# A change to a kernel

A Trainium2 kernel in raw Bass. Each change is traced through the code before it is run; then its result is given, and at the end why.

## The inputs

From the reference program:

~~~python
kernel_name = 'mk_seq_postln_d2_jaxref_r4_d88a14'
~~~

The reference program's inputs, by name, type and shape:

~~~text
L0_attn_x: float32 [4, 2048, 256]
L0_attn_Wq: float32 [256, 256]
L0_attn_bq: float32 [256]
L0_attn_Wk: float32 [256, 256]
L0_attn_bk: float32 [256]
L0_attn_Wv: float32 [256, 256]
L0_attn_bv: float32 [256]
L0_attn_Wo: float32 [256, 256]
L0_attn_bo: float32 [256]
L0_attn_orf: float32 [64, 16]
L0_ffn_w_gate: float32 [704, 256]
L0_ffn_w_up: float32 [704, 256]
L0_ffn_w_down: float32 [256, 704]
L1_attn_wq: float32 [256, 256]
L1_attn_wk_a: float32 [64, 256]
L1_attn_wk_b: float32 [256, 64]
L1_attn_wv_a: float32 [64, 256]
L1_attn_wv_b: float32 [256, 64]
L1_attn_wo: float32 [256, 256]
L1_ffn_w_router: float32 [256, 8]
L1_ffn_wi: float32 [8, 256, 1024]
L1_ffn_wo: float32 [8, 1024, 256]
~~~

## The kernel

This version passes the check below. Parts that the changes do not touch are left out, as marked.

~~~python
from contextlib import ExitStack
import numpy as np
import concourse.bass as bass
from concourse import mybir
F32 = mybir.dt.float32
BF16 = mybir.dt.bfloat16
I32 = mybir.dt.int32
U32 = mybir.dt.uint32
ALU = mybir.AluOpType
ACT = mybir.ActivationFunctionType
AX = mybir.AxisListType.X
P = 128
NT = 64
D = 256
CH = 16
EPS_LN = 1e-5
MAGIC = 1.5 * 2.0 ** 22
SLOTS = 2560
CAP = 160
ORDER = "MVMSSMBSMS"
class Done:
    def __init__(self, sem=None, value=None):
        self.sem, self.value, self.needed = sem, value, False
class Queue:
    def __init__(self, sem):
        self.sem, self.items = sem, []
    def do(self, fn):
        d = Done(self.sem)
        self.items.append((fn, d))
        return d
    def wait(self, *dones):
        for d in dones:
            if d is not None:
                d.needed = True
                self.items.append((None, d))
    def number(self):
        n = 0
        for fn, d in self.items:
            if fn is not None and d.needed and d.sem is self.sem:
                n += 1
                d.value = n
    def emit(self, eng):
        seen = {}
        for fn, d in self.items:
            if fn is None:
                if seen.get(id(d.sem), 0) < d.value:
                    eng.wait_ge(d.sem, d.value)
                    seen[id(d.sem)] = d.value
            else:
                ins = fn(eng)
                if d.sem is not self.sem:
                    ins.then_inc(d.sem, 16)
                elif d.needed:
                    ins.then_inc(d.sem, 1)
class Dmas:
    def __init__(self, queue, sems):
        self.queue, self.sems, self.n, self.last = queue, sems, 0, [None] * len(sems)
    def start(self, fn):
        i = self.n % len(self.sems)
        self.n += 1
        v = 16
        if self.last[i] is not None:
            self.queue.wait(self.last[i])
            v = self.last[i].value + 16
        d = Done(self.sems[i], v)
        self.queue.items.append((fn, d))
        self.last[i] = d
        return d
    def drain(self):
        self.queue.wait(*self.last)
def build(nc, t):
    with ExitStack() as ctx:
        program(nc, t, ctx)
def program(nc, t, ctx):
    def sb(name, shape, dt=F32):
        return ctx.enter_context(nc.sbuf_tensor(name, shape, dt))
    def sem(name):
        return ctx.enter_context(nc.semaphore(name))
    def dram(name, shape, dt=F32):
        return nc.dram_tensor(name, shape, dt, kind="Internal").ap()
    PE, AC, VE, PO, SP = (Queue(sem(n)) for n in ("s_pe", "s_act", "s_dve", "s_pool", "s_sp"))
    dma = Dmas(SP, [sem(f"s_d{i}") for i in range(24)])
    pdma = Dmas(PO, [sem(f"s_g{i}") for i in range(16)])
    ps = ctx.enter_context(nc.psum_tensor("ps", [P, 4096], F32))
    bank = lambda i, n=1: ps[:, 512 * i:512 * (i + n)]
# ... lines 86 to 91 left out
    ARENA = 52200
    arena = sb("arena", [P, ARENA])
    X = arena[:, 0:NT * D].rearrange("p (a b) -> p a b", a=NT)
    L = sb("L", [P, 64, 8])[:, :, :]
    top = [NT * D]
    def take(shape, dt=F32):
        n = int(np.prod(shape[1:]))
        w = n if dt in (F32, I32, U32) else (n + 1) // 2
        w = (w + 7) // 8 * 8
        v = arena[:, top[0]:top[0] + w]
        top[0] += w
        assert top[0] <= ARENA, top[0]
        if dt != F32:
            v = v.bitcast(dt)
        v = v[:, 0:n]
        if len(shape) == 3:
            v = v.rearrange("p (a b) -> p a b", a=shape[1])
        elif len(shape) == 4:
            v = v.rearrange("p (a b c) -> p a b c", a=shape[1], b=shape[2])
        elif len(shape) == 5:
            v = v.rearrange("p (a b c d) -> p a b c d", a=shape[1], b=shape[2], c=shape[3])
        return v
    def load(dst, src):
        return dma.start(lambda e: e.dma_start(dst, src))
    def copy(q, dst, src):
        if q is AC:
            return AC.do(lambda e: e.activation(dst, src, ACT.Copy))
        return q.do(lambda e: e.tensor_copy(dst, src))
    def mm(out, a, b, start=True, stop=True, skip=False):
        return PE.do(lambda e: e.matmul(out, a, b, start=start, stop=stop, skip_group_check=skip))
    def tr(out, a, n=P):
        return PE.do(lambda e: e.transpose(out, a, ident[0:n, 0:n]))
    def tt(q, out, a, b, op):
        return q.do(lambda e: e.tensor_tensor(out, a, b, op))
    def ts(q, out, a, s1, s2, op0, op1=None):
        if op1 is None:
            return q.do(lambda e: e.tensor_scalar(out, a, s1, None, op0))
        return q.do(lambda e: e.tensor_scalar(out, a, s1, s2, op0, op1))
    def stt(out, a, s, b, op0, op1):
        return VE.do(lambda e: e.scalar_tensor_tensor(out=out, in0=a, scalar=s, in1=b, op0=op0, op1=op1))
    def red(out, a, op, **k):
        return VE.do(lambda e: e.tensor_reduce(out, a, AX, op, **k))
    def act(out, a, f, bias=0.0, scale=1.0):
        return AC.do(lambda e: e.activation(out, a, f, bias=bias, scale=scale))
# ... lines 136 to 138 left out
    ln_n = [0]
    def norm_stats(v, written):
        i = ln_n[0] % 8
        ln_n[0] += 1
        VE.wait(*written)
        for j in range(4):
            src = v[:, j, :]
            dst = stat[:, i, j, :]
            s = VE.do(lambda e, src=src, dst=dst: e.bn_stats(dst, src))
        VE.wait(s)
        for j in range(4):
            dst, src = mv[:, i, j, :], stat[:, i, j, :]
            a = VE.do(lambda e, src=src, dst=dst: e.bn_aggr(dst, src))
        PO.wait(a, ready["nhalf"])
        vp = ts(PO, vpe[:, i, :], mv[:, i, :, 1], EPS_LN, None, ALU.add)
        PO.wait(vp)
        r = tt(PO, rstd[:, i, :], vpe[:, i, :], nhalf[:, :], ALU.pow)
        return i, r
    def norm_apply(v, i, r, q=None):
        q = q or VE
        q.wait(r)
        d = []
        for j in range(4):
            dst = v[:, j, :]
            m, s = mv[:, i, j, 0:1], rstd[:, i, j:j + 1]
            d.append(q.do(lambda e, dst=dst, m=m, s=s: e.tensor_scalar(dst, dst, m, s, ALU.subtract, ALU.mult)))
        return d
    def quant(x, n, sc, rs, xn, c, done, split=True):
        b = n // 16
        blk = lambda v: v.rearrange("p (b k) -> p b k", k=16)
        wide = lambda v: v.unsqueeze(2).to_broadcast([P, b, 16])
        VE.wait(*done)
        d = red(rs, blk(x), ALU.max, apply_absolute_value=True)
        VE.wait(d)
        d = ts(VE, sc, rs, 1.0 / 6.0, 1e-12, ALU.mult, ALU.max)
        VE.wait(d)
        d = VE.do(lambda e: e.reciprocal(rs, sc))
        VE.wait(d)
        d = ts(VE, rs, rs, 1.0 - 2.0 ** -24, None, ALU.mult)
        VE.wait(d)
        d = tt(VE, blk(xn), blk(x), wide(rs), ALU.mult)
        VE.wait(d)
        d = ts(VE, c.bitcast(I32), xn.bitcast(I32), 0x7F800000, None, ALU.bitwise_and)
        VE.wait(d)
        d = ts(VE, c, c, 1.0, MAGIC, ALU.max, ALU.mult)
        q = PO if split else VE
        q.wait(d)
        d = tt(q, xn, xn, c, ALU.add)
        q.wait(d)
        d = tt(q, xn, xn, c, ALU.subtract)
        def rescale(q):
            q.wait(d)
            return tt(q, blk(xn), blk(xn), wide(sc), ALU.mult)
        return rescale
# ... lines 193 to 196 left out
    bfree = [[] for _ in range(8)]
# ... lines 198 to 200 left out
    def weights():
        zero = VE.do(lambda e: e.memset(W, 0.0))
        last = q = None
        for name, dst in (("wg", wgT), ("wu", wuT), ("wd", wdT)):
            SP.wait(zero if name == "wg" else q)
            if name == "wd":
                d = [load(W[:, 0:1408].rearrange("p (a b) -> p a b", a=2), t["wd"].rearrange("(a p) b -> p a b", p=P))]
# ... lines 208 to 231 left out
    WT = {n: take([P, 2, 256]) for n in "qkvo"}
# ... lines 233 to 256 left out
    def fetch(C, buf, free):
        SP.wait(*free)
        return load(buf.rearrange("p a b -> p (a b)"), t["xT"][C, :, :])
    wl, bl = {}, {}
# ... lines 261 to 266 left out
    z = VE.do(lambda e: e.memset(Wblk, 0.0))
    SP.wait(z)
    ol = [load(Wblk[16 * h:16 * h + 16, 64 * h:64 * h + 64], t["orfT"]) for h in range(8)]
    VE.wait(*ol)
# ... lines 271 to 282 left out
    def residual(C):
        x = load(X[:, 4 * C:4 * C + 4, :], t["x"][512 * C:512 * C + 512, :].rearrange("(a p) d -> p a d", p=P))
        PO.wait(x, bl["o"])
        v = X[:, 4 * C:4 * C + 4, :]
        xo[C] = tt(PO, v, v, bvo["o"].unsqueeze(1).to_broadcast([P, 4, D]), ALU.add)
# ... lines 288 to 294 left out
    def keys(b):
        pend = None
        def products(f, i, j, pd, vd, first):
            PE.wait(pd, vd)
            if first:
                PE.wait(*bfree[3])
            for G in range(4):
                for k in range(4):
                    h = 8 * (G // 2) + 2 * k + G % 2
                    d = mm(bank(3)[32 * k:32 * k + 32, 64 * G:64 * G + 64], va[i][:, j, h, :], phi[f][:, 64 * h:64 * h + 64],
                           first and G == 0, False, True)
            fr["phi"][f] = [d]
            return d
        for c in range(4):
            C = 4 * b + c
# ... lines 310 to 369 left out
        bfree[3] = [a]
# ... lines 371 to 382 left out
        bfree[0] = [kvd[b]]
        yield
    def queries(b):
        V, Dn = kvV[b % 2], kvD[b % 2]
        stats = None
        for c in range(4):
            C = 4 * b + c
# ... lines 390 to 423 left out
            for ht in range(2):
# ... lines 425 to 443 left out
                VE.wait(d, *fr["rB"])
                r = VE.do(lambda e: e.reciprocal(rB, bank(7)))
                bfree[7] = [r]
                PE.wait(*bfree[4])
# ... lines 448 to 460 left out
            for g in range(2):
                bb = (7, 4)[g]
                PE.wait(at, wl["o"], *bfree[bb])
                for j in range(2):
                    for k in range(2):
                        T = 2 * g + j
                        d = mm(bank(bb)[:, 256 * j:256 * j + 256], aT[i][:, k, T * P:(T + 1) * P], WT["o"][:, k, :], k == 0, k == 1)
                VE.wait(d, xo[C])
                v = X[:, 4 * C + 2 * g:4 * C + 2 * g + 2, :]
                wr.append(tt(VE, v, bank(bb).rearrange("p (a b) -> p a b", a=2), v, ALU.add))
                bfree[bb] = [wr[-1]]
                yield
            fr["aT"][i] = [d]
            xv = X[:, 4 * C:4 * C + 4, :]
            stats = (xv, *norm_stats(xv, wr))
        yield
        final0[C] = norm_apply(*stats)
    def together(*gens):
        gens = list(gens)
        while gens:
            for g in list(gens):
                if next(g, gens) is gens:
                    gens.remove(g)
    for C in range(8):
        residual(C)
    xqd = [fetch(0, xq_[0], []), fetch(1, xq_[1], [])]
    together(keys(0), weights())
    SP.wait(ready["w4_turned"])
    for C in range(8, CH):
        residual(C)
    for b in range(4):
        together(queries(b), *([keys(b + 1)] if b < 3 else []))
    top[0] = mark0
    s0 = [PE.items[-1][1], final0[-1][-1]]
    NB = 4
    xq = [take([P, 256]) for _ in range(NB)]
    xc = [take([P, 256]) for _ in range(NB)]
    xs = [[take([P, 16]) for _ in range(2)] for _ in range(NB)]
    xqT = [take([P, 2, P]) for _ in range(2)]
    sg = [take([P, 704]) for _ in range(2)]
    hh = [take([P, 704]) for _ in range(NB)]
    hn = [take([P, 704]) for _ in range(NB)]
    hc = [take([P, 704]) for _ in range(NB)]
    hs = [[take([P, 44]) for _ in range(2)] for _ in range(NB)]
    hT = [take([P, 6, P]) for _ in range(2)]
    for q in (AC, VE, PO, PE):
        q.wait(*s0)
    xq_free, hn_free = [[] for _ in range(NB)], [[] for _ in range(NB)]
    xqT_free, hT_free = [[], []], [[], []]
    sg_free = [[], []]
    done1 = {}
    def quant_x(T):
        i = T % NB
        return quant(X[:, T, :], 256, xs[i][0], xs[i][1], xq[i], xc[i], final0[T // 4] + xq_free[i])(PO)
    def turn_x(T, xd):
        i, b = T % NB, T % 2
        PE.wait(xd, *bfree[6])
        for k in range(2):
            d = tr(bank(6)[:, k * P:(k + 1) * P], xq[i][:, k * P:(k + 1) * P])
        xq_free[i] = [d]
        AC.wait(d, *xqT_free[b])
        a = copy(AC, xqT[b], bank(6)[:, 0:256].rearrange("p (a b) -> p a b", a=2))
        bfree[6] = [a]
        return a
    def up(T, a):
        i, b = T % NB, T % 2
        PE.wait(a, ready["w4"])
        for w, b0 in ((wgT, 0), (wuT, 2)):
            PE.wait(*bfree[b0], *bfree[b0 + 1])
            for k in range(2):
                for n in range(2):
                    d = mm(bank(b0 + n)[:, 0:352], xqT[b][:, k, :], w[:, k, n * 352:(n + 1) * 352], k == 0, k == 1)
            if b0 == 0:
                AC.wait(d, *sg_free[b])
                v = bank(0, 2).rearrange("p (a b) -> p a b", a=2)[:, :, 0:352]
                s = act(sg[b].rearrange("p (a b) -> p a b", a=2), v, ACT.Silu)
                bfree[0] = bfree[1] = [s]
        xqT_free[b] = [d]
        VE.wait(s, d, *hn_free[i])
        v = bank(2, 2).rearrange("p (a b) -> p a b", a=2)[:, :, 0:352]
        h = tt(VE, hh[i].rearrange("p (a b) -> p a b", a=2), v, sg[b].rearrange("p (a b) -> p a b", a=2), ALU.mult)
        bfree[2] = bfree[3] = [h]
        sg_free[b] = [h]
        return h
    def quant_h(T, hd):
        i = T % NB
        return quant(hh[i], 704, hs[i][0], hs[i][1], hn[i], hc[i], [hd])
    def turn_h(T, qd):
        i, b = T % NB, T % 2
        PE.wait(qd, *bfree[4], *bfree[5])
        for g in range(2):
            for k in range(3):
                kk = 3 * g + k
                n = 64 if kk == 5 else P
                d = PE.do(lambda e, g=g, k=k, kk=kk, n=n: e.transpose(bank(4 + g)[0:n, k * P:(k + 1) * P],
                                                                     hn[i][:, kk * P:kk * P + n], ident[:, :]))
            if g == 0:
                AC.wait(d, *hT_free[b])
                a = copy(AC, hT[b][:, 0:3, :].rearrange("p a b -> p (a b)"), bank(4)[:, 0:384])
                bfree[4] = [a]
            else:
                AC.wait(d)
                a1 = copy(AC, hT[b][:, 3:5, :].rearrange("p a b -> p (a b)"), bank(5)[:, 0:256])
                a2 = copy(AC, hT[b][0:64, 5, :], bank(5)[0:64, 256:384])
                bfree[5] = [a2]
        hn_free[i] = [d]
        return a, a1, a2
    def down(T, turned):
        b = T % 2
        PE.wait(*turned, *bfree[7])
        for k in range(6):
            n = 64 if k == 5 else P
            d = mm(bank(7)[:, 0:256], hT[b][0:n, k, :], wdT[0:n, k, :], k == 0, k == 5)
        hT_free[b] = [d]
        VE.wait(d)
        w = tt(VE, X[:, T, :], bank(7)[:, 0:256], X[:, T, :], ALU.add)
        bfree[7] = [w]
        return w
    final1 = []
    stored1 = []
    x1d = dram("x1d", (8192, D))
    xds = {0: quant_x(0), 1: quant_x(1)}
    hds, qds, wrs_ = {}, {}, {}
    late = []
    def settle(T0, xv, st):
        f = norm_apply(xv, *st)
        SP.wait(*f)
        stored1.append(load(x1d[P * T0:P * T0 + 512, :].rearrange("(a p) d -> p a d", p=P), xv))
        final1.append(f)
    xts, hts = {0: turn_x(0, xds[0])}, {}
    for T in range(NT + 3):
        if 0 <= T - 1 < NT:
            qds[T - 1] = quant_h(T - 1, hds[T - 1])
        if T + 2 < NT:
            xds[T + 2] = quant_x(T + 2)
        if 0 <= T - 2 < NT:
            qds[T - 2] = qds[T - 2](VE)
        if T + 1 < NT:
            xts[T + 1] = turn_x(T + 1, xds[T + 1])
        if 0 <= T - 3:
            hts[T - 3] = turn_h(T - 3, qds[T - 3])
        if T < NT:
            hds[T] = up(T, xts[T])
        if 0 <= T - 3:
            wrs_[T - 3] = down(T - 3, hts[T - 3])
            if (T - 3) % 4 == 3:
                T0 = T - 6
                xv = X[:, T0:T0 + 4, :]
                late.append((T0, xv, norm_stats(xv, [wrs_[T0 + k] for k in range(4)])))
            elif late:
                settle(*late.pop())
    settle(*late.pop())
    top[0] = 0
    s1 = [PE.items[-1][1], final1[-1][-1], bfree[4][0], bfree[0][0]]
    for q in (AC, VE, PO, PE, SP):
        q.wait(*s1, *stored1)
    x2d = dram("x2d", (8192, D))
    qd = dram("qd", (4, 6, 256, 2048), BF16)
    kd = dram("kd", (4, 6, 256, 2048), BF16)
    vdr = dram("vdr", (4, 16, 4, P, P))
    wqR = take([P, 2, 256])
    wkaT = take([P, 2, P])
    wkR = take([P, 256])
    wvb = take([P, 256])
    wo1 = take([P, 2, 256])
    wr8 = take([P, 2, 8])
    sel = take([P, 68])
    QS = take([P, 8, 2048], BF16)
    KS = take([P, 8, 2048], BF16)
    QM = take([P, 4, 2048], BF16)
    KM = take([P, 4, 2048], BF16)
    VA = [take([P, 16, 128]) for _ in range(2)]
    vst = [take([P, 16, 32]) for _ in range(2)]
    Pb = [take([P, 512]) for _ in range(8)]
    mx4s = [take([P, 64, 4]) for _ in range(2)]
    mxr = take([P, 64])
    mrow = take([P, 2, P], BF16)
    mres = take([P, P])
    Ob = take([P, 512])
    den = take([P, 16])
    at2s = [take([P, 16, 256]) for _ in range(2)]
    xc2 = take([P, 4, 256])
    x2T = take([P, 2, 512])
    lat = take([P, 512])
    parts = take([P, 3, 2, 512], BF16)
    pres = take([P, 2, 512])
    eb = take([P, 4, 256])
    aT2 = take([P, 2, P])
    rT2 = take([P, 2, P])
    rot = eb[:, 0, :].rearrange("p (a b) -> p a b", a=2)
    wq1 = eb[:, 1:3, :]
    wkb = eb[:, 3, 0:128].rearrange("p (a b) -> p a b", a=2)
    l1 = [load(eb[:, 0, :], t["rot"]), load(wq1.rearrange("p a b -> p (a b)"), t["wq1"]),
          load(eb[:, 3, 0:128], t["wkb"])]
    l2 = [load(wkaT.rearrange("p a b -> p (a b)"), t["wkvaT"]), load(wvb[64:128, :], t["wvbT"]),
          load(wo1.rearrange("p a b -> p (a b)"), t["wo1T"]), load(sel, t["sel"]),
          load(wr8.rearrange("p a b -> p (a b)"), t["wr"])]
    PE.wait(*l1)
    for k in range(2):
        for o in range(2):
            d = mm(bank(0)[:, 256 * k + P * o:256 * k + P * o + P], wq1[:, o, k * P:(k + 1) * P], rot[:, o, :])
    for o in range(2):
        dk_ = mm(bank(1)[0:64, P * o:P * o + P], wkb[:, o, :], rot[:, o, :])
    AC.wait(d)
    wq_d = copy(AC, wqR.rearrange("p a b -> p (a b)"), bank(0))
    AC.wait(dk_)
    wk_d = copy(AC, wkR[0:64, :], bank(1)[0:64, 0:256])
    bfree = [[wq_d], [wk_d]] + [[] for _ in range(6)]
    vst_free = [[VE.do(lambda e, v=v: e.memset(v, 1.0))] for v in vst]
    ones_d = VE.do(lambda e: e.memset(KS[96:98, :, :], 1.0))
    PBF = [[] for _ in range(8)]
    slot_free = [[] for _ in range(8)]
    final2, stored2 = [], []
    VA_free = [[], []]
    mrow_free, Ob_free, at2_free = [], [], [[], []]
    nu = [0]
    pf = {"xc": [], "x2": [], "lat": [], "parts": [], "pres": [], "eb": [dk_, d], "aT": [], "rT": []}
    prepared = {}
    def prep(b, bks):
        st, n = [], 0
        def nb():
            nonlocal n
            n += 1
            bb = bks[n % len(bks)]
            PE.wait(*bfree[bb])
            return bb
        for c in range(4):
            C = 4 * b + c
            SP.wait(*pf["xc"])
            xd = load(xc2, x1d[512 * C:512 * C + 512, :].rearrange("(a p) d -> p a d", p=P))
            yield
            PE.wait(xd)
            for k in range(2):
                bb = nb()
                for j in range(4):
                    d = tr(bank(bb)[:, j * P:(j + 1) * P], xc2[:, j, k * P:(k + 1) * P])
                AC.wait(d, *pf["x2"])
                e = copy(AC, x2T[:, k, :], bank(bb))
                bfree[bb] = [e]
                yield
            pf["xc"] = [d]
            PE.wait(e, *l2)
            bb = nb()
            for k in range(2):
                d = mm(bank(bb), wkaT[:, k, :], x2T[:, k, :], k == 0, k == 1)
            AC.wait(d, *pf["lat"])
            la = copy(AC, lat, bank(bb))
            bfree[bb] = [la]
            yield
            for w, dr in (("q", qd), ("k", kd)):
                PO.wait(*pf["parts"])
                rs = []
                for ht in range(2):
                    PE.wait(wq_d, wk_d)
                    bb = nb()
                    if w == "q":
                        for k in range(2):
                            d = mm(bank(bb), wqR[:, k, ht * P:(ht + 1) * P], x2T[:, k, :], k == 0, k == 1)
                        pf["x2"] = [d]
                    else:
                        PE.wait(la)
                        d = mm(bank(bb), wkR[0:64, ht * P:(ht + 1) * P], lat[0:64, :])
                    AC.wait(d, *pf["pres"])
                    a = copy(AC, pres[:, ht, :], bank(bb))
                    bfree[bb] = [a]
                    rs.append(a)
                    yield
                PO.wait(*rs)
                l = copy(PO, parts[:, 0, :, :], pres)
                PO.wait(l)
                l = tt(PO, pres, pres, parts[:, 0, :, :], ALU.subtract)
                PO.wait(l)
                l = copy(PO, parts[:, 1, :, :], pres)
                PO.wait(l)
                l = tt(PO, parts[:, 2, :, :], pres, parts[:, 1, :, :], ALU.subtract)
                pf["pres"] = [l]
                SP.wait(l)
                pf["parts"] = []
                for n_, i in enumerate((0, 1, 0, 1, 2, 0) if w == "q" else (0, 0, 1, 1, 0, 2)):
                    dst = dr[b, n_, :, 512 * c:512 * c + 512].rearrange("(a p) t -> p a t", p=P)
                    pf["parts"].append(load(dst, parts[:, i, :, :]))
                st += pf["parts"]
                yield
            for j in range(4):
                PE.wait(la)
                bb = nb()
                d = mm(bank(bb)[:, 0:256], lat[64:128, j * P:(j + 1) * P], wvb[64:128, :])
                AC.wait(d, *vst_free[j % 2])
                v = copy(AC, vst[j % 2][:, :, 0:16], bank(bb)[:, 0:256].rearrange("p (a b) -> p a b", a=16))
                bfree[bb] = [v]
                SP.wait(v)
                vst_free[j % 2] = [load(vdr[b, 4 * c + j].rearrange("g p c -> p g c"),
                                        vst[j % 2].rearrange("p (g a) b -> p g (a b)", g=4))]
                st += vst_free[j % 2]
                yield
            pf["lat"] = [d]
        prepared[b] = st
    groups = [(b, g) for b in range(4) for g in range(4)]
    def fetch_group(n):
        b, g = groups[n]
        SP.wait(*prepared[b])
        ld = []
        for i in range(4):
            h = 4 * g + i
            s = 4 * (n % 2) + i
            SP.wait(*slot_free[s])
            ld += [load(QS[0:96, s, :], qd[b, :, 16 * h:16 * h + 16, :]),
                   load(KS[0:96, s, :], kd[b, :, 16 * h:16 * h + 16, :])]
        SP.wait(*VA_free[n % 2])
        ld.append(load(VA[n % 2], vdr[b, :, g].rearrange("k p c -> p k c")))
        return ld
    def fetch_max(n, i, free):
        b, g = groups[n]
        h = 4 * g + i
        SP.wait(*prepared[b], *free)
        return [load(m[r:r + 64, i, :], dr[b, 0:4, 16 * h:16 * h + 16, :])
                for m, dr in ((QM, qd), (KM, kd)) for r in (0, 64)]
    rows = {}
    mtile = [0]
    def maxima():
        nonlocal mrow_free
        lds = [fetch_max(0, i, []) for i in range(4)]
        mx_free = [[], []]
        for n in range(16):
            mx4 = mx4s[n % 2]
            for i in range(4):
                PE.wait(*lds[i])
                for qt in range(16):
                    for kc in range(4):
                        bb = 5 + mtile[0] % 3
                        mtile[0] += 1
                        r = slice(64 * (kc % 2), 64 * (kc % 2) + 64)
                        PE.wait(*bfree[bb])
                        d = mm(bank(bb), QM[r, i, qt * P:(qt + 1) * P], KM[r, i, kc * 512:(kc + 1) * 512])
                        VE.wait(d, *mx_free[n % 2])
                        m = red(mx4[:, i * 16 + qt, kc:kc + 1], bank(bb), ALU.max)
                        bfree[bb] = [m]
                        yield
                if n < 15:
                    while groups[n + 1][0] not in prepared:
                        background()
                    lds[i] = fetch_max(n + 1, i, [d])
            VE.wait(m)
            m = red(mxr, mx4, ALU.max, negate=True)
            mx_free[n % 2] = [m]
            yield
            PE.wait(m, *bfree[4])
            d = tr(bank(4)[0:64, 0:P], mxr)
            AC.wait(d, *mrow_free)
            a = copy(AC, mrow[0:64, 0, :], bank(4)[0:64, 0:P])
            VE.wait(a)
            r = tt(VE, mres[0:64, :], bank(4)[0:64, 0:P], mrow[0:64, 0, :], ALU.subtract)
            bfree[4] = [r]
            PO.wait(r)
            m = copy(PO, mrow[0:64, 1, :], mres[0:64, :])
            SP.wait(m)
            out = []
            for i in range(4):
                s = 4 * (n % 2) + i
                SP.wait(*slot_free[s])
                for k in range(2):
                    out.append(load(QS[96 + k:97 + k, s, :], mrow[16 * i:16 * i + 16, k, :]))
            mrow_free = list(out)
            rows[n] = out
    def finish(b, w):
        at2 = at2s[b % 2]
        for q4 in range(4):
            T0 = 16 * b + 4 * q4
            SP.wait(*pf["eb"])
            ed = load(eb, x1d[P * T0:P * T0 + 512, :].rearrange("(a p) d -> p a d", p=P))
            wr = []
            for j in range(4):
                T = 4 * q4 + j
                PE.wait(w, *bfree[4])
                for k in range(2):
                    d = tr(bank(4)[:, k * P:(k + 1) * P], at2[:, T, k * P:(k + 1) * P])
                AC.wait(d, *pf["aT"])
                a = copy(AC, aT2.rearrange("p a b -> p (a b)"), bank(4)[:, 0:256])
                bfree[4] = [a]
                at2_free[b % 2] = [d]
                yield
                PE.wait(a, *bfree[4])
                for k in range(2):
                    d = mm(bank(4)[:, 0:256], aT2[:, k, :], wo1[:, k, :], k == 0, k == 1)
                pf["aT"] = [d]
                VE.wait(d, ed)
                wr.append(tt(VE, eb[:, j, :], bank(4)[:, 0:256], eb[:, j, :], ALU.add))
                bfree[4] = [wr[-1]]
                yield
            st = norm_stats(eb, wr)
            yield
            yield
            f = norm_apply(eb, *st)
            final2.append(f)
            SP.wait(*f)
            sd = load(x2d[P * T0:P * T0 + 512, :].rearrange("(a p) d -> p a d", p=P), eb)
            stored2.append(sd)
            yield
            for j in range(4):
                PE.wait(*f, *bfree[4])
                for k in range(2):
                    d = tr(bank(4)[:, k * P:(k + 1) * P], eb[:, j, k * P:(k + 1) * P])
                AC.wait(d, *pf["rT"])
                a = copy(AC, rT2.rearrange("p a b -> p (a b)"), bank(4)[:, 0:256])
                bfree[4] = [a]
                yield
                PE.wait(a, *bfree[4])
                for k in range(2):
                    dd = mm(bank(4)[:, 0:8], rT2[:, k, :], wr8[:, k, :], k == 0, k == 1)
                pf["rT"] = [dd]
                VE.wait(dd)
                c = copy(VE, L[:, T0 + j, :], bank(4)[:, 0:8])
                bfree[4] = [c]
                yield
            pf["eb"] = [sd, d]
        ready["L"] = c
    bg = []
    def background():
        while bg:
            try:
                next(bg[0])
                return
            except StopIteration:
                bg.pop(0)
    def attend(n, ld):
        nonlocal Ob_free
        b, g = groups[n]
        at2 = at2s[b % 2]
        slots = [4 * (n % 2) + i for i in range(4)]
        steps = [(qc, kt) for qc in range(4) for kt in range(16)]
        exps = []
        done = []
        def scores(st, i):
            qc, kt = steps[st]
            if st == 0:
                PE.wait(*ld, *rows[n], ones_d)
            b0 = nu[0] % 3
            f = nu[0] % 8
            nu[0] += 1
            s = slots[i]
            PE.wait(*bfree[b0])
            d = mm(bank(b0), KS[0:98, s, kt * P:(kt + 1) * P], QS[0:98, s, qc * 512:(qc + 1) * 512])
            AC.wait(d, *PBF[f])
            a = act(Pb[f], bank(b0), ACT.Exp, scale=0.25)
            bfree[b0] = [a]
            exps.append((f, a))
            return d
        def values(st):
            qc, kt = steps[st]
            four = [exps.pop(0) for _ in range(4)]
            PE.wait(*[a for _, a in four])
            if kt == 0:
                PE.wait(*bfree[3])
            for i in range(4):
                d = mm(bank(3)[32 * i:32 * i + 32, :], VA[n % 2][:, kt, 32 * i:32 * i + 32], Pb[four[i][0]], kt == 0, kt == 15)
            for f, _ in four:
                PBF[f] = [d]
            return d
        def close(qc, d):
            nonlocal Ob_free
            AC.wait(d, *Ob_free)
# ... lines 922 to 929 left out
            VE.wait(d)
            r = VE.do(lambda e: e.reciprocal(den.rearrange("p (a b) -> p a b", a=4), v[:, :, 64:68]))
            VE.wait(r, *at2_free[b % 2])
            for i in range(4):
                w = tt(VE, at2[:, 4 * qc + i, 64 * g:64 * g + 64].rearrange("p (a b) -> p a b", a=4),
                       v[:, i, 0:64].rearrange("p (a b) -> p a b", a=4),
                       den[:, 4 * i:4 * i + 4].unsqueeze(2).to_broadcast([P, 4, 16]), ALU.mult)
            bfree[4] = [w]
            done.append(w)
        closing = iter(())
        for st in range(66):
            head = 0
            for part in ORDER:
                if part == "M":
                    next(mx, None)
                elif part == "S" and st < 64:
                    sc = scores(st, head)
                    head += 1
                elif part == "V" and st > 1:
                    d = values(st - 2)
                    if (st - 1) % 16 == 0:
                        closing = close((st - 1) // 16 - 1, d)
                        next(closing)
                    elif (st - 1) % 16 == 1:
                        next(closing, None)
                elif part == "B" and st % 2:
                    background()
        next(closing, None)
        for s in slots:
            slot_free[s] = [sc]
        VA_free[n % 2] = [d]
        return done[-1]
    for _ in prep(0, [0, 1, 2, 3, 4]):
        pass
    mx = maxima()
    while 0 not in rows:
        next(mx)
    ld = {0: fetch_group(0)}
    for _ in range(16):
        next(mx)
    for n, (b, g) in enumerate(groups):
        if g == 0 and b < 3:
            bg.insert(0, prep(b + 1, [4]))
        if n + 1 < 16:
            while groups[n + 1][0] not in prepared:
                background()
            ld[n + 1] = fetch_group(n + 1)
        w = attend(n, ld[n])
        if g == 3:
            bg.append(finish(b, w))
        while n + 1 < 16 and n + 1 not in rows:
            next(mx)
    while bg:
        background()
    top[0] = 0
    s2 = [PE.items[-1][1], final2[-1][-1], AC.items[-1][1], ready["L"]]
    for q in (AC, VE, PO, PE, SP):
        q.wait(*s2)
    SP.wait(*stored2)
    X = take([P, NT, D])
    xld = [load(X[:, 4 * c:4 * c + 4, :], x2d[512 * c:512 * c + 512, :].rearrange("(a p) d -> p a d", p=P)) for c in range(CH)]
    xin = dram("xin", (SLOTS, D))
    eo = dram("eo", (SLOTS, D))
    tri = take([P, 256])
    trib = take([P, 256], BF16)
    seg = take([P, 1024])
    iot = take([P, 3, 64, 8])
# ... lines 997 to 1001 left out
    M = take([P, 16, 2, 32], BF16)
# ... lines 1003 to 1007 left out
    zt = take([P, 5120])
    zd = VE.do(lambda e: e.memset(zt, 0.0))
    SP.wait(zd)
    zl = load(xin.rearrange("(p a) d -> p (a d)", p=P), zt)
    lr = [load(tri, t["tri"]), load(seg, t["seg"]),
# ... lines 1013 to 1015 left out
    bfree = [[] for _ in range(8)]
    bc8 = lambda v: v.unsqueeze(2).to_broadcast([P, 64, 8])
    c1 = red(m1, L, ALU.max)
    VE.wait(c1)
    c1 = tt(VE, L, L, bc8(m1), ALU.subtract)
    AC.wait(c1)
    c1 = act(pr, L, ACT.Exp)
    VE.wait(c1)
    c1 = red(m1, pr, ALU.add)
    VE.wait(c1)
    c1 = VE.do(lambda e: e.reciprocal(m1, m1))
    VE.wait(c1)
    c1 = tt(VE, pr, pr, bc8(m1), ALU.mult)
    for k in range(2):
        VE.wait(c1)
        c1 = red(gk[:, k, :], pr, ALU.max)
        VE.wait(c1)
        c1 = tt(VE, tmp, pr, bc8(gk[:, k, :]), ALU.is_equal)
# ... lines 1034 to 1036 left out
        VE.wait(c1)
        c1 = red(m1, tmp, ALU.min)
        VE.wait(c1)
        c1 = tt(VE, mk[:, k, :, :], tmp, bc8(m1), ALU.is_equal)
# ... lines 1041 to 1078 left out
    for T in range(NT):
# ... lines 1080 to 1091 left out
    wfree, hfree, xrfree, xrTfree, erfree = [[], []], [[], []], [[], []], [[], []], [[], []]
    SP.wait(zl)
    SEGS = [(0, 128), (128, 128), (256, 64)]
    wloads = {}
    def wload(e_):
        i = e_ % 2
        SP.wait(*wfree[i])
        wloads[e_] = [load(wi[i].rearrange("p a b -> p (a b)"), t["wi"][e_, :, :]),
                      load(wo[i].rearrange("p a b -> p (a b)"), t["wo2"][e_, :, :])]
    wload(0)
    wload(1)
    SP.wait(*disp)
    eod = []
    bfree = [[] for _ in range(8)]
    for b_ in range(4, 8):
        bfree[b_] = [c1]
    for e_ in range(8):
        i = e_ % 2
        SP.wait(*xrfree[i])
        base = 320 * e_
        d1 = [load(xr[i][:, 0:2, :], xin[base:base + 256, :].rearrange("(a p) d -> p a d", p=P)),
# ... lines 1113 to 1148 left out
        wfree[i] = [d]
        SP.wait(a)
        erfree[i] = [load(eo[base:base + 256, :].rearrange("(a p) d -> p a d", p=P), er[i][:, 0:2, :]),
                     load(eo[base + 256:base + 320, :], er[i][0:64, 2, :])]
# ... lines 1153 to 1161 left out
    for T in range(NT):
# ... lines 1163 to 1176 left out
        if T % 4 == 3:
            xv = X[:, T - 3:T + 1, :]
            f = norm_apply(xv, *norm_stats(xv, [w]))
            SP.wait(*f)
            outs.append(load(t["out"][P * (T - 3):P * (T + 1), :].rearrange("(a p) d -> p a d", p=P), X[:, T - 3:T + 1, :]))
    dma.drain()
# ... lines 1183 to 1187 left out
    def _(eng):
        PE.emit(eng)
    @block.scalar
    def _(eng):
        AC.emit(eng)
    @block.vector
    def _(eng):
        VE.emit(eng)
    @block.gpsimd
    def _(eng):
        PO.emit(eng)
    @block.sync
    def _(eng):
        SP.emit(eng)
# ... lines 1202 to 1205 left out
    kt = lambda w, n: f(np.asarray(w).T.reshape(-1, P, n).transpose(1, 0, 2).reshape(P, -1))
# ... lines 1207 to 1263 left out
def kernel(**inputs):
    import concourse.bacc as _bacc
    from concourse.bass_utils import run_bass_kernel_spmd as _run
    nc = _bacc.Bacc("TRN2", target_bir_lowering=False, num_devices=1)
    arrays = layout(inputs)
    t = {n: nc.dram_tensor("in_" + n, v.shape, mybir.dt.from_np(v.dtype), kind="ExternalInput").ap() for n, v in arrays.items()}
    t["out"] = nc.dram_tensor("out_y", (8192, D), F32, kind="ExternalOutput").ap()
    build(nc, t)
    r = _run(nc, [{"in_" + n: v for n, v in arrays.items()}], core_ids=[0])
    return r.results[0]["out_y"].reshape(4, 2048, D)
~~~

## The check

Each version is built for the chip and then run in the instruction-level simulator with its race detector on. The run must end, and the outputs must be finite and agree with the reference within bounds. A version can fail by a data race, a semaphore race, a deadlock, NaN or inf, wrong values, a read of memory that it has not written, or a refusal by the build. The simulator fills memory that was never written with NaN and refuses most reads of bytes that still belong to an earlier tile.

## Change 1, to the kernel above

~~~diff
--- before.py
+++ after.py
@@ -18,6 +18,9 @@
 SLOTS = 2560
 CAP = 160
 ORDER = "MVMSSMBSMS"
+START = 20
+RATE = ((1, 1), (1, 1))
+LEAD = 20
 class Done:
     def __init__(self, sem=None, value=None):
         self.sem, self.value, self.needed = sem, value, False
@@ -503,7 +506,7 @@
     hc = [take([P, 704]) for _ in range(NB)]
     hs = [[take([P, 44]) for _ in range(2)] for _ in range(NB)]
     hT = [take([P, 6, P]) for _ in range(2)]
-    for q in (AC, VE, PO, PE):
+    for q in (AC, VE, PO, PE, SP):
         q.wait(*s0)
     xq_free, hn_free = [[] for _ in range(NB)], [[] for _ in range(NB)]
     xqT_free, hT_free = [[], []], [[], []]
@@ -514,13 +517,13 @@
         return quant(X[:, T, :], 256, xs[i][0], xs[i][1], xq[i], xc[i], final0[T // 4] + xq_free[i])(PO)
     def turn_x(T, xd):
         i, b = T % NB, T % 2
-        PE.wait(xd, *bfree[6])
+        PE.wait(xd, *bfree[7])
         for k in range(2):
-            d = tr(bank(6)[:, k * P:(k + 1) * P], xq[i][:, k * P:(k + 1) * P])
+            d = tr(bank(7)[:, 256 + k * P:256 + (k + 1) * P], xq[i][:, k * P:(k + 1) * P])
         xq_free[i] = [d]
         AC.wait(d, *xqT_free[b])
-        a = copy(AC, xqT[b], bank(6)[:, 0:256].rearrange("p (a b) -> p a b", a=2))
-        bfree[6] = [a]
+        a = copy(AC, xqT[b], bank(7)[:, 256:512].rearrange("p (a b) -> p a b", a=2))
+        bfree[7] = [a]
         return a
     def up(T, a):
         i, b = T % NB, T % 2
@@ -579,45 +582,11 @@
     final1 = []
     stored1 = []
     x1d = dram("x1d", (8192, D))
-    xds = {0: quant_x(0), 1: quant_x(1)}
-    hds, qds, wrs_ = {}, {}, {}
-    late = []
-    def settle(T0, xv, st):
-        f = norm_apply(xv, *st)
-        SP.wait(*f)
-        stored1.append(load(x1d[P * T0:P * T0 + 512, :].rearrange("(a p) d -> p a d", p=P), xv))
-        final1.append(f)
-    xts, hts = {0: turn_x(0, xds[0])}, {}
-    for T in range(NT + 3):
-        if 0 <= T - 1 < NT:
-            qds[T - 1] = quant_h(T - 1, hds[T - 1])
-        if T + 2 < NT:
-            xds[T + 2] = quant_x(T + 2)
-        if 0 <= T - 2 < NT:
-            qds[T - 2] = qds[T - 2](VE)
-        if T + 1 < NT:
-            xts[T + 1] = turn_x(T + 1, xds[T + 1])
-        if 0 <= T - 3:
-            hts[T - 3] = turn_h(T - 3, qds[T - 3])
-        if T < NT:
-            hds[T] = up(T, xts[T])
-        if 0 <= T - 3:
-            wrs_[T - 3] = down(T - 3, hts[T - 3])
-            if (T - 3) % 4 == 3:
-                T0 = T - 6
-                xv = X[:, T0:T0 + 4, :]
-                late.append((T0, xv, norm_stats(xv, [wrs_[T0 + k] for k in range(4)])))
-            elif late:
-                settle(*late.pop())
-    settle(*late.pop())
-    top[0] = 0
-    s1 = [PE.items[-1][1], final1[-1][-1], bfree[4][0], bfree[0][0]]
-    for q in (AC, VE, PO, PE, SP):
-        q.wait(*s1, *stored1)
     x2d = dram("x2d", (8192, D))
     qd = dram("qd", (4, 6, 256, 2048), BF16)
     kd = dram("kd", (4, 6, 256, 2048), BF16)
     vdr = dram("vdr", (4, 16, 4, P, P))
+    top1 = top[0]
     wqR = take([P, 2, 256])
     wkaT = take([P, 2, P])
     wkR = take([P, 256])
@@ -625,28 +594,31 @@
     wo1 = take([P, 2, 256])
     wr8 = take([P, 2, 8])
     sel = take([P, 68])
+    eb = take([P, 4, 256])
+    vst = [take([P, 16, 32]) for _ in range(2)]
+    x2T = take([P, 2, 512])
+    lat = take([P, 512])
+    parts = take([P, 3, 2, 512], BF16)
+    pres = take([P, 2, 512])
+    QM = take([P, 4, 2048], BF16)
+    KM = take([P, 4, 2048], BF16)
+    mxr = take([P, 16])
+    mrow = take([P, 2, P], BF16)
+    mres = take([P, P])
+    mx4s = [take([P, 16, 4])]
+    top[0] = 0
     QS = take([P, 8, 2048], BF16)
     KS = take([P, 8, 2048], BF16)
-    QM = take([P, 4, 2048], BF16)
-    KM = take([P, 4, 2048], BF16)
     VA = [take([P, 16, 128]) for _ in range(2)]
-    vst = [take([P, 16, 32]) for _ in range(2)]
     Pb = [take([P, 512]) for _ in range(8)]
-    mx4s = [take([P, 64, 4]) for _ in range(2)]
-    mxr = take([P, 64])
-    mrow = take([P, 2, P], BF16)
-    mres = take([P, P])
+    mx4s.append(take([P, 16, 4]))
     Ob = take([P, 512])
     den = take([P, 16])
     at2s = [take([P, 16, 256]) for _ in range(2)]
     xc2 = take([P, 4, 256])
-    x2T = take([P, 2, 512])
-    lat = take([P, 512])
-    parts = take([P, 3, 2, 512], BF16)
-    pres = take([P, 2, 512])
-    eb = take([P, 4, 256])
     aT2 = take([P, 2, P])
     rT2 = take([P, 2, P])
+    assert top[0] <= top1, (top[0], top1)
     rot = eb[:, 0, :].rearrange("p (a b) -> p a b", a=2)
     wq1 = eb[:, 1:3, :]
     wkb = eb[:, 3, 0:128].rearrange("p (a b) -> p a b", a=2)
@@ -655,19 +627,19 @@
     l2 = [load(wkaT.rearrange("p a b -> p (a b)"), t["wkvaT"]), load(wvb[64:128, :], t["wvbT"]),
           load(wo1.rearrange("p a b -> p (a b)"), t["wo1T"]), load(sel, t["sel"]),
           load(wr8.rearrange("p a b -> p (a b)"), t["wr"])]
-    PE.wait(*l1)
+    PE.wait(*l1, *bfree[6])
     for k in range(2):
         for o in range(2):
-            d = mm(bank(0)[:, 256 * k + P * o:256 * k + P * o + P], wq1[:, o, k * P:(k + 1) * P], rot[:, o, :])
+            d = mm(bank(6)[:, 256 * k + P * o:256 * k + P * o + P], wq1[:, o, k * P:(k + 1) * P], rot[:, o, :])
+    AC.wait(d)
+    wq_d = copy(AC, wqR.rearrange("p a b -> p (a b)"), bank(6))
+    PE.wait(wq_d)
     for o in range(2):
-        dk_ = mm(bank(1)[0:64, P * o:P * o + P], wkb[:, o, :], rot[:, o, :])
-    AC.wait(d)
-    wq_d = copy(AC, wqR.rearrange("p a b -> p (a b)"), bank(0))
+        dk_ = mm(bank(6)[0:64, P * o:P * o + P], wkb[:, o, :], rot[:, o, :])
     AC.wait(dk_)
-    wk_d = copy(AC, wkR[0:64, :], bank(1)[0:64, 0:256])
-    bfree = [[wq_d], [wk_d]] + [[] for _ in range(6)]
+    wk_d = copy(AC, wkR[0:64, :], bank(6)[0:64, 0:256])
+    bfree[6] = [wk_d]
     vst_free = [[VE.do(lambda e, v=v: e.memset(v, 1.0))] for v in vst]
-    ones_d = VE.do(lambda e: e.memset(KS[96:98, :, :], 1.0))
     PBF = [[] for _ in range(8)]
     slot_free = [[] for _ in range(8)]
     final2, stored2 = [], []
@@ -686,19 +658,25 @@
             return bb
         for c in range(4):
             C = 4 * b + c
-            SP.wait(*pf["xc"])
-            xd = load(xc2, x1d[512 * C:512 * C + 512, :].rearrange("(a p) d -> p a d", p=P))
+            if b:
+                xv = xc2
+                SP.wait(*pf["xc"])
+                xd = [load(xc2, x1d[512 * C:512 * C + 512, :].rearrange("(a p) d -> p a d", p=P))]
+            else:
+                xv = X[:, 4 * C:4 * C + 4, :]
+                xd = final1[C]
             yield
-            PE.wait(xd)
+            PE.wait(*xd)
             for k in range(2):
                 bb = nb()
                 for j in range(4):
-                    d = tr(bank(bb)[:, j * P:(j + 1) * P], xc2[:, j, k * P:(k + 1) * P])
+                    d = tr(bank(bb)[:, j * P:(j + 1) * P], xv[:, j, k * P:(k + 1) * P])
                 AC.wait(d, *pf["x2"])
                 e = copy(AC, x2T[:, k, :], bank(bb))
                 bfree[bb] = [e]
                 yield
-            pf["xc"] = [d]
+            if b:
+                pf["xc"] = [d]
             PE.wait(e, *l2)
             bb = nb()
             for k in range(2):
@@ -777,51 +755,54 @@
                 for m, dr in ((QM, qd), (KM, kd)) for r in (0, 64)]
     rows = {}
     mtile = [0]
+    mbanks = [6]
     def maxima():
         nonlocal mrow_free
         lds = [fetch_max(0, i, []) for i in range(4)]
         mx_free = [[], []]
         for n in range(16):
-            mx4 = mx4s[n % 2]
-            for i in range(4):
-                PE.wait(*lds[i])
-                for qt in range(16):
-                    for kc in range(4):
-                        bb = 5 + mtile[0] % 3
-                        mtile[0] += 1
-                        r = slice(64 * (kc % 2), 64 * (kc % 2) + 64)
-                        PE.wait(*bfree[bb])
-                        d = mm(bank(bb), QM[r, i, qt * P:(qt + 1) * P], KM[r, i, kc * 512:(kc + 1) * 512])
-                        VE.wait(d, *mx_free[n % 2])
-                        m = red(mx4[:, i * 16 + qt, kc:kc + 1], bank(bb), ALU.max)
-                        bfree[bb] = [m]
-                        yield
-                if n < 15:
-                    while groups[n + 1][0] not in prepared:
-                        background()
-                    lds[i] = fetch_max(n + 1, i, [d])
-            VE.wait(m)
-            m = red(mxr, mx4, ALU.max, negate=True)
-            mx_free[n % 2] = [m]
-            yield
-            PE.wait(m, *bfree[4])
-            d = tr(bank(4)[0:64, 0:P], mxr)
-            AC.wait(d, *mrow_free)
-            a = copy(AC, mrow[0:64, 0, :], bank(4)[0:64, 0:P])
-            VE.wait(a)
-            r = tt(VE, mres[0:64, :], bank(4)[0:64, 0:P], mrow[0:64, 0, :], ALU.subtract)
-            bfree[4] = [r]
-            PO.wait(r)
-            m = copy(PO, mrow[0:64, 1, :], mres[0:64, :])
-            SP.wait(m)
-            out = []
-            for i in range(4):
-                s = 4 * (n % 2) + i
-                SP.wait(*slot_free[s])
-                for k in range(2):
-                    out.append(load(QS[96 + k:97 + k, s, :], mrow[16 * i:16 * i + 16, k, :]))
-            mrow_free = list(out)
-            rows[n] = out
+            for qc in range(4):
+                mx4 = mx4s[qc % 2]
+                for i in range(4):
+                    PE.wait(*lds[i])
+                    for q in range(4):
+                        qt = 4 * qc + q
+                        for kc in range(4):
+                            bb = mbanks[mtile[0] % len(mbanks)]
+                            mtile[0] += 1
+                            r = slice(64 * (kc % 2), 64 * (kc % 2) + 64)
+                            PE.wait(*bfree[bb])
+                            d = mm(bank(bb), QM[r, i, qt * P:(qt + 1) * P], KM[r, i, kc * 512:(kc + 1) * 512])
+                            if len(mbanks) == 1:
+                                yield
+                            VE.wait(d, *mx_free[qc % 2])
+                            m = red(mx4[:, 4 * i + q, kc:kc + 1], bank(bb), ALU.max)
+                            bfree[bb] = [m]
+                            yield
+                    if qc == 3 and n < 15:
+                        while groups[n + 1][0] not in prepared:
+                            background()
+                        lds[i] = fetch_max(n + 1, i, [d])
+                VE.wait(m)
+                m = red(mxr, mx4, ALU.max, negate=True)
+                mx_free[qc % 2] = [m]
+                yield
+                PE.wait(m, *bfree[4])
+                d = tr(bank(4)[0:16, 0:P], mxr)
+                AC.wait(d, *mrow_free)
+                a = copy(AC, mrow[0:16, 0, :], bank(4)[0:16, 0:P])
+                yield
+                VE.wait(a)
+                r = tt(VE, mres[0:16, :], bank(4)[0:16, 0:P], mrow[0:16, 0, :], ALU.subtract)
+                bfree[4] = [r]
+                PO.wait(r)
+                m = copy(PO, mrow[0:16, 1, :], mres[0:16, :])
+                mrow_free = []
+                for i in range(4):
+                    s = 4 * (n % 2) + i
+                    SP.wait(m, *slot_free[s])
+                    mrow_free += [load(QS[96 + k:97 + k, s, qc * 512:(qc + 1) * 512], mrow[4 * i:4 * i + 4, k, :]) for k in range(2)]
+                rows[n, qc] = mrow_free
     def finish(b, w):
         at2 = at2s[b % 2]
         for q4 in range(4):
@@ -893,7 +874,11 @@
         def scores(st, i):
             qc, kt = steps[st]
             if st == 0:
-                PE.wait(*ld, *rows[n], ones_d)
+                PE.wait(*ld, ones_d)
+            if kt == 0:
+                while (n, qc) not in rows:
+                    next(mx)
+                PE.wait(*rows[n, qc])
             b0 = nu[0] % 3
             f = nu[0] % 8
             nu[0] += 1
@@ -959,13 +944,60 @@
             slot_free[s] = [sc]
         VA_free[n % 2] = [d]
         return done[-1]
-    for _ in prep(0, [0, 1, 2, 3, 4]):
-        pass
     mx = maxima()
-    while 0 not in rows:
+    def early():
+        yield from prep(0, [6])
+        for _ in range(2 * 63):
+            next(mx)
+            yield
+    side = early()
+    xds = {0: quant_x(0), 1: quant_x(1)}
+    hds, qds, wrs_ = {}, {}, {}
+    late = []
+    def settle(T0, xv, st):
+        f = norm_apply(xv, *st)
+        SP.wait(*f)
+        stored1.append(load(x1d[P * T0:P * T0 + 512, :].rearrange("(a p) d -> p a d", p=P), xv))
+        final1.append(f)
+    xts, hts = {0: turn_x(0, xds[0])}, {}
+    for T in range(NT + 3):
+        k = (0, 0) if T < START else RATE[0 in prepared]
+        for _ in range(k[0]):
+            next(side, None)
+        if 0 <= T - 1 < NT:
+            qds[T - 1] = quant_h(T - 1, hds[T - 1])
+        if T + 2 < NT:
+            xds[T + 2] = quant_x(T + 2)
+        if 0 <= T - 2 < NT:
+            qds[T - 2] = qds[T - 2](VE)
+        if T + 1 < NT:
+            xts[T + 1] = turn_x(T + 1, xds[T + 1])
+        if 0 <= T - 3:
+            hts[T - 3] = turn_h(T - 3, qds[T - 3])
+        for _ in range(k[1]):
+            next(side, None)
+        if T < NT:
+            hds[T] = up(T, xts[T])
+        if 0 <= T - 3:
+            wrs_[T - 3] = down(T - 3, hts[T - 3])
+            if (T - 3) % 4 == 3:
+                T0 = T - 6
+                xv = X[:, T0:T0 + 4, :]
+                late.append((T0, xv, norm_stats(xv, [wrs_[T0 + k] for k in range(4)])))
+            elif late:
+                settle(*late.pop())
+    settle(*late.pop())
+    s1 = [PE.items[-1][1], final1[-1][-1], bfree[4][0], bfree[0][0]]
+    for q in (AC, VE, PO, PE, SP):
+        q.wait(*s1, *stored1)
+    while 0 not in prepared:
+        next(side)
+    mbanks[:] = [5, 6, 7]
+    ones_d = VE.do(lambda e: e.memset(KS[96:98, :, :], 1.0))
+    ld = {0: fetch_group(0)}
+    while (0, 0) not in rows:
         next(mx)
-    ld = {0: fetch_group(0)}
-    for _ in range(16):
+    for _ in range(LEAD):
         next(mx)
     for n, (b, g) in enumerate(groups):
         if g == 0 and b < 3:
@@ -977,8 +1009,6 @@
         w = attend(n, ld[n])
         if g == 3:
             bg.append(finish(b, w))
-        while n + 1 < 16 and n + 1 not in rows:
-            next(mx)
     while bg:
         background()
     top[0] = 0
~~~

### Trace

**Step 1. The hunks in order.**
- Constants `START = 20`, `RATE`, `LEAD = 20`.
- SP joins the wait on `s0`.
- `turn_x` moves from bank 6 to bank 7, columns 256:512, under `bfree[7]`.
- The MLP loop moves down. Next-phase buffers are split: some above `top1`, the rest from word 0 under `assert top[0] <= top1`.
- The `rot` products use bank 6 alone. `bfree` is no longer rebuilt, and the `KS` ones memset moves.
- `prep` for b=0 reads `X` after `final1[C]`, without `xc2`.
- `maxima` works per `qc`: `mxr` of 16 columns, `mbanks`, new yields, `rows[n, qc]`.
- `scores` pulls `mx` until its row exists.
- `early()` interleaves `prep(0, [6])` and up to 126 `mx` steps with the MLP loop. The loop ending `n + 1 not in rows` is removed.

**Step 2. Space.** The MLP block from `mark0` takes 14464 words: 1024+1024+128+512+1408+3·2816+384+1536. The upper block adds 16552: 1880 for weights and `sel`, 1024 `eb`, 1024 `vst`, 1024 `x2T`, 512 `lat`, 1536 `parts`, 1024 `pres`, 8192 for `QM` and `KM`, and 336 for the small ones. The low block is 34896: 16384+4096+4096+64+512+16+8192+1024+512. `mark0` depends on left-out lines, so the full total cannot be formed and nothing is charged here.

**Step 3. Does the new SP wait cover the early loads?** `eb`, `wqR` and their neighbours may lie over first-phase buffers. SP now waits for the last PE item and the last `final0` operation. The final projection feeds the last VE add and normalisation. The printed dependencies close this one.

**Step 4. Bank 7 sharing.** Iteration T calls `turn_x(T+1)`, which waits on `w` from the previous `down` and sets `bfree[7] = [a]`. `down(T-3)` then waits on `a`. At T=0 there is no `down`, and `turn_x(1)` waits on the copy of `turn_x(0)`. At T=30, `down(27)` waits on the copy of `turn_x(31)`. From T=63 there is no `turn_x`, and each `down` waits on the previous `w`. The six accumulating matmuls are adjacent on PE, so no transpose enters the group. `PE.wait(*turned, *bfree[7])` closes it.

**Step 5. Does `final1[C]` exist when `prep(0)` needs it?** Statistics come at T=6, 10, 14, 18 and `settle` at T=7, 11, 15, 19. The side work starts at T=20, so indices 0 to 3 exist. `PE.wait(*xd)` orders the reads.

**Step 6. Side counts and low memory.** T=20..66 is 47 trips of two steps, 94 in all. `prep` yields 14 per chunk, 56 in all, which leaves 38 `mx` steps, or 19 tiles on bank 6. `mx4s[1]` lies in low memory but is first used at `qc=1`. The cap of 126 steps stays below the 128 that the 64 tiles of `qc=0` take, so it is not touched during the MLP. After the loop all five queues wait on `s1` and `stored1`. The `QS` loads also wait on `prepared[0]`, whose stores descend from the `X` transposes. The `KS` memset covers tiles 32..63, whose readers are in `s1` and `stored1`. No overlap is found.

**Step 7. Row transfers.** `mxr` is [P,16], so `tr(bank(4)[0:16, 0:P], mxr)` has the right shape. `mrow[4 * i:4 * i + 4, k, :]` holds 4×128 = 512 values for a 512-column slice. Each `out` list waits on `m` through SP, and the next row's AC write waits on `mrow_free`.

**Step 8. Who owns bank 4 across the new yield?** The sequence is:
`PE.wait(m, *bfree[4])`, `d = tr(bank(4)[0:16, 0:P], mxr)`, `a = copy(AC, mrow[0:16, 0, :], bank(4)[0:16, 0:P])`, `yield`, then the VE subtract that reads bank 4 and only then `bfree[4] = [r]`.
While the generator is suspended, `bfree[4]` still names the former user. Another user traced there would wait on neither `a` nor `r`. The question is whether one is traced there.

**Step 9. Counting the yields.** With three banks, one `qc` gives 64 tile yields, one after `mxr` and one after the `mrow` copy, so 66. The loop `while (0, 0) not in rows` stops at yield 1 of `qc=1`, and `LEAD` brings it to yield 21. `attend(0)` makes four M calls per step. The M call numbered m reaches yield 21+m, so the bank 4 yield comes at m=45, the first M of st=11. `ORDER` puts V and then another M next. V at st=11 uses bank 3 and calls no `close`, since (11−1)%16 is 10. That occurrence is harmless.

**Step 10. The next occurrence.** It comes at m=45+66=111. 110 = 4·27+2, so it is the third M of st=27. At st=16 row (0,1) already exists (set at m=46), so `scores` adds no call. `ORDER = "MVMSSMBSMS"` has B right after the third M, and `st % 2` is 1, so `background()` runs. At n=0, `bg[0]` is `prep(1, [4])`. Odd steps 1..27 make this its 14th call. Its calls per chunk are: 1 load, 2 and 3 transposes, 4 `lat`, 5 to 7 q, 8 to 10 k, 11 to 14 the four v pieces. Call 14 is j=3:
`PE.wait(la)`, `bb = nb()`, `d = mm(bank(bb)[:, 0:256], lat[64:128, ...], wvb[64:128, :])`.
`nb()` waits on `bfree[4]`, still the AC copy from j=2, which the transpose itself had already awaited.

**Step 11. Does anything else order them?** On PE this matmul directly follows the `mxr` transpose and writes partitions 0..127, columns 0..255, of bank 4. The AC copy reads partitions 0..15, columns 0..127, after the transpose. PE has no wait on that copy before the matmul. The VE subtract, traced at the fourth M, waits only on `a`; the matmul never waits for it. The Trainium skill's PSUM page says that two engines on one bank and quadrant are not arbitrated and raise a collision error, so queue order within PE does not protect the AC or VE read. The residual in `mres` could also be taken from value data. The replaced code had no yield between copy and subtract, so nothing could enter there.

**Step 12. Remaining places.** M calls per group are 264, and `maxima` yields 4·66 = 264, so the lead persists. Rows for n=2 come during `attend(1)` and `attend(2)`, after `slot_free` of slots 0..3 is set. Every traced wait names a `Done` already created, so no cycle of waits appears. `mbanks[:] = [5, 6, 7]` is read with the bank held in local `bb`, so a suspended tile keeps its bank.

**Step 13. Weighing.** The bank 4 overlap follows from trace-time counting and exists on every schedule, since no semaphore joins the accesses. Damaged row residuals would be a later consequence. The space total stays open but shows no fault. The forecast is a report of an unordered access on PSUM bank 4 between the PE matmul of `prep(1)` and the ACT or Vector read of the maxima transpose.

Verdict before the run: it fails with a data race (chance of passing: 4 in 100).

### Result

The version failed with a data race.

~~~text
PsumBankConflict: PSUM bank conflict (core 0): Activation READ(ps) and the earlier PE WRITE(ps) both use PSUM bank 4, partitions 0-31, and nothing orders them: the earlier instruction is PE instruction #4179 and engine Activation is only synchronized with PE instructions through #4178.
Prior Instruction I-5455 :  PE Matmult out=[dt.float32@ps_set+2048:[[4096, 128], [1, 256]]] in=[dt.float32@arena_set+3377024:[[52200, 64], [1, 256]], dt.float32@arena_set+3381336:[[52200, 64], [1, 128]]] start_tensor_calc=True stop_tensor_calc=True tile_size=(64, 128) tile_position=(64, 0)  update:S[s_pe]++1
Current Instruction I-29044 : ACT Activation wait:S[s_d19]>=144 out=[dt.bfloat16@arena_set+102864:[[104400, 16], [1, 128]]] in=[dt.float32@ps_set+2048:[[4096, 16], [1, 128]], 0, 1, 0] func=ActivationFunctionType.Copy  update:S[s_act]++1
~~~

## Trying a fix

Steps 10 and 11 found it: PE #4179 is the `lat[64:128, ...]` matmul at `tile_position=(64, 0)`, ACT's `mrow` copy knows PE only through #4178, and the stale `bfree[4]` joins neither. Bank 4 must be fully read and its release recorded before the new `yield`.

~~~diff
--- before.py
+++ after.py
@@ -792,8 +792,9 @@
                 AC.wait(d, *mrow_free)
                 a = copy(AC, mrow[0:16, 0, :], bank(4)[0:16, 0:P])
+                a = copy(AC, mres[0:16, :], bank(4)[0:16, 0:P])
+                bfree[4] = [a]
                 yield
                 VE.wait(a)
-                r = tt(VE, mres[0:16, :], bank(4)[0:16, 0:P], mrow[0:16, 0, :], ALU.subtract)
-                bfree[4] = [r]
+                r = tt(VE, mres[0:16, :], mres[0:16, :], mrow[0:16, 0, :], ALU.subtract)
                 PO.wait(r)
                 m = copy(PO, mrow[0:16, 1, :], mres[0:16, :])
~~~

Both readers of bank 4 are now ACT copies, and the second is in `bfree[4]` before the `yield`; the subtract touches only `mres` and `mrow`. Rewriting `mres` is safe because `mrow_free` loads follow the Pool copy `m`, which follows `r`. The 66 yields per `qc` and the space stay unchanged. The remaining risk is a hidden fault in the unknown space total or in the left-out lines of `close`; it is moderate. Chance of passing: 82 in 100.

The patched version passed the check.

The run confirms that a second ACT copy into `mres`, recorded in `bfree[4]` before the `yield`, removes the reported conflict; the patched version was not run on a chip. It cures the fault: the next user of bank 4 waits for both copies, and the subtract no longer touches PSUM. It costs one more ACT instruction per row and keeps the new `yield`. The hunks of change 1 were tested together, not alone.

## Why change 1 failed

The deciding rule comes from the code: the next user of a bank waits only on what `bfree` names. Where another user of the bank can be traced at a `yield`, `bfree` must by then name an operation that follows every pending reader, unless something else orders them. The new `yield` between a lone bank 6 product and its reduction breaks nothing, because no other generator uses bank 6 then. Before the change no `yield` stood between the copy and `bfree[4] = [r]`, so no other generator could be traced there. That the reported meeting is the one at st=27 is likely, since the message prints no step.

A chip could be harmed: where the two accesses overlap in time, the PSUM page gives error 1004 and mostly wrong read data for a TensorE write against a ScalarE read in one bank and quadrant. The product could also overwrite the transpose first. No chip run is shown.

The trace in hindsight. The forecast was right, and steps 8 to 11 decided it. The message reports the ACT copy; the Vector read was not reported, and the patched version takes it out of PSUM too.

Step 7 is false in "Each `out` list waits on `m`": the changed code has no `out`, and the loads go into `mrow_free`.

Step 2's open total is settled: `mrow` starts at 102864/2 = word 51432, so the top is 51432+128+128+64 = 51752 of 52200. Then `top1` is 35200, above 34896. Step 3 rests partly on left-out lines.

To carry over. When a yield is added to a generator that shares a PSUM bank with other generators, check whether another user of the bank can be traced at that yield, by counting the calls. If one can, the bank's free list must by then name an operation that follows every pending reader, or some other wait must order them.
